# A change to a kernel

A Trainium2 kernel in raw Bass. Each change is traced through the code before it is run; then its result is given, and at the end why.

## The inputs

From the reference program:

~~~python
kernel_name = 'mk_xattn_ffn_d1_seqx_r4_3e3110'
~~~

The reference program's inputs, by name, type and shape:

~~~text
x: float32 [1, 2048, 256]
ctx_1024: float32 [1, 1601, 256]
L0_xattn_Wq: float32 [256, 256]
L0_xattn_bq: float32 [256]
L0_xattn_Wk: float32 [256, 256]
L0_xattn_bk: float32 [256]
L0_xattn_Wv: float32 [256, 256]
L0_xattn_bv: float32 [256]
L0_xattn_Wo: float32 [256, 256]
L0_xattn_bo: float32 [256]
L0_ffn_W_in: float32 [256, 1024]
L0_ffn_b_in: float32 [1024]
L0_ffn_W_out: float32 [1024, 256]
L0_ffn_b_out: float32 [256]
~~~

## The kernel

This version passes the check below. Parts that the changes do not touch are left out, as marked.

~~~python
import concourse.bass as bass
from concourse import mybir
from contextlib import ExitStack
import numpy as np
T = 2048
TC = 1601
D = 256
FF = 1024
NA, NB = 128, 16
NS, NG, NJ = 64, 16, 4
NM = 32
TOPK = int(2 * np.log(T))
AF = TC // NB
AP = 112
def shape_tables():
    a, b = np.arange(NA), np.arange(NB)
    F = np.zeros((NA, NS, 2))
# ... lines 18 to 55 left out
    out = {
# ... lines 57 to 62 left out
        "FR": np.tile(F.reshape(NA, NG, NJ, 2).transpose(2, 1, 3, 0).reshape(NS, 256), (2, 1)),
# ... lines 64 to 82 left out
def build(nc, x, ctx_in, wqT, wkT, wvT, wo, winT, wout, cols, rows, tab, turn, out, at):
    f32, bf16, f16 = mybir.dt.float32, mybir.dt.bfloat16, mybir.dt.float16
    ALU, ACT, AX = mybir.AluOpType, mybir.ActivationFunctionType, mybir.AxisListType
# ... lines 86 to 89 left out
    with es:
        SL = 4096
        arena = es.enter_context(nc.sbuf_tensor("arena", [128, 9 * SL], f32))
        def slot(n, cols=SL, skip=0):
            return arena[:, n * SL + skip:n * SL + skip + cols]
        xs = slot(0)
        cx = slot(1)
        xh = slot(2)
        xt = slot(3)
        BU = slot(4, 2048).rearrange("p (g c) -> p g c", g=NG)
        MIX = slot(4, 2048, 2048).rearrange("p (g c) -> p g c", g=NG)
        ct = slot(5)
        yn = slot(6)
        qt = slot(7)
        wraw = slot(8)
        H = arena[:, 1 * SL:5 * SL].rearrange("p (f t) -> p f t", f=8)
# ... lines 106 to 110 left out
        def sb(name, shape, dt=f32):
            return es.enter_context(nc.sbuf_tensor(name, shape, dt))
        tabs = sb("tabs", [128, NCONST])
        def tb(name, p=128):
# ... lines 115 to 127 stand in the diff
        rowv = sb("rowv", [128, 2 * D])
        scr = sb("scr", [128, 4, 1024])
        scr16 = scr[:].rearrange("p n c -> p (n c)").bitcast(mybir.dt.int16)\
                      .rearrange("p (n c two) -> p n c two", n=4, two=2)[:, :, :, 0]
        winq_t = scr[:, 3, :].bitcast(bf16).rearrange("p (f d) -> p f d", f=8)
        gram = scr[:, 0, 0:512].rearrange("p (g c) -> p g c", g=NG)
# ... lines 134 to 136 left out
        ins = sb("ins", [128, NM])
        wide = sb("wide", [128, 2, 512])
        sm = sb("sm", [128, 800])
        sq = [0]
        def small(n, p=128):
# ... lines 142 to 155 stand in the diff
        cand = scr[0:NB, 2, 0:256]
        left = scr[0:NB, 2, 256:256 + 128]
        left2 = scr[:, 2, 512:512 + 256]
# ... lines 159 to 161 left out
        ss1, ss2 = small(8), small(8)
        ym, hm, am, yb, hb = small(4), small(17), small(1), small(1), small(1)
        ysc, hsc, sc1, sc2 = small(1), small(1), small(8), small(1)
        a1, a2, a3 = small(1, 1), small(1, 1), small(1, 1)
# ... lines 166 to 182 stand in the diff
                 "yq_scale hhi_first hu_a hu_d hu_p hhi_ready hq_ready o_ready out_done ct_ready ones_ready rs2_ready pool_chain xt_a xt_d identb_ready").split()
        S = {n: sem(n) for n in names}
# ... lines 185 to 198 stand in the diff
        for i in range(0, 8, 2):
            order += [("TY", i), ("TY", i + 1), ("HT", 1 + i // 2)]
        order += [("AM1", 0), ("AM2", 0), ("HT", 5)]
        order += [("M1", i) for i in range(8)] + [("WG1", 0)] + [("M1", i) for i in range(8, 16)] + [("WG2", 0)]
        order += [("M1", i) for i in range(16, 32)] + [("HT", 6), ("HM1", 0), ("HM2", 0), ("HT", 7)]
        order += [("M2", i) for i in range(8)]
        nth = {u: n for n, u in enumerate(order)}
# ... lines 206 to 215 stand in the diff
            "WVO": lambda i: [(S["wvo_ready"], 1)],
            "BVO": lambda i: [(S["bvo_ready"], 1)],
            "UU": lambda i: [(S["ab_ready"], i + 1)],
# ... lines 219 to 230 stand in the diff
            "TR": lambda i: [(S["tr_a"], i + 1)],
            "IV": lambda i: [(S["x2_ready"], i + 1)],
            "TY": lambda i: [(S["yt_ready"], i + 1)],
            "AM1": lambda i: [(S["a1_ready"], 1)],
            "AM2": lambda i: [(S["ysc_ready"], 1)],
            "M1": lambda i: [(S["h_ready"], i + 1)],
            "HM1": lambda i: [(S["ha_ready"], 1)],
# ... lines 238 to 249 stand in the diff
            return h[:, n % 8, 1024 * (n // 8):1024 * (n // 8) + 1024]
        def rounded_by(n):
            by_dve, by_pool = sum(k <= n for k in DVE_ROUNDS), sum(k <= n for k in POOL_ROUNDS)
# ... lines 253 to 255 left out
        def bank(stage, i):
            return ps[:, nth[stage, i] % 8, :]
        def filled(eng, stage, i):
            eng.wait_ge(S["pe"], nth[stage, i] + 1)
        def take_bank(pe, stage, i):
            n = nth[stage, i]
            if n >= 8:
                prev, k = order[n - 8]
                for s, v in emptied[prev](k):
                    pe.wait_ge(s, v)
            return bank(stage, i)
        block = es.enter_context(nc.Block())
        @block.sync
        def _(sp):
            c3 = ctx_in[0].rearrange("(a b) d -> a (b d)", b=NB)
            n0, n1 = at["F"][1], at["IN0"][1]
            sp.dma_start(tabs[:, 0:n0], tab[:, 0:n0]).then_inc(S["ld_F"], 16)
# ... lines 273 to 279 stand in the diff
                sp.dma_start(xs[:, 1024 * i:1024 * i + 1024], x3[:, 1024 * i:1024 * i + 1024]).then_inc(ld_xs[i], 16)
            sp.dma_start(tabs[:, n0:n1], tab[:, n0:n1]).then_inc(S["ld_in"], 16)
            sp.dma_start(wvT_s, wvT.rearrange("(h p) n -> p h n", p=128)).then_inc(S["ld_wv"], 16)
            sp.dma_start(wo_s, wo.rearrange("(h p) n -> p h n", p=128)).then_inc(S["ld_wv"], 16)
            sp.dma_start(tabs[:, n1:NCONST], tab[:, n1:NCONST]).then_inc(S["ld_tab"], 16)
            sp.dma_start(wraw[:, 0:2048].rearrange("p (f d) -> p f d", f=8),
                         winT.rearrange("(f p) d -> p f d", p=128)).then_inc(S["ld_win"], 16)
            sp.dma_start(rowv[:], rows[0:1, :].to_broadcast([128, 2 * D])).then_inc(S["ld_row"], 16)
            sp.dma_start(BU.rearrange("p g c -> p (g c)"), turn).then_inc(S["ld_turn"], 16)
# ... lines 289 to 304 left out
        def _(pool):
# ... lines 306 to 311 left out
            g.memset(ones[:], 1.0).then_inc(S["ones_ready"], 1)
# ... lines 313 to 319 left out
            g.memset(wide[:], 0.0).then_inc(S["wide_zero"], 1)
            g.memset(MIX, 0.0).then_inc(S["nz_ready"], 1)
            pool.wait_ge(S["wide_zero"], 1)
# ... lines 323 to 328 left out
            g.tensor_copy(i4[:, :, 0, :], tb("IN0").rearrange("p (s r) -> p s r", r=2)).then_inc(S["ind_ready"], 1)
            pool.wait_ge(S["ind_ready"], 1)
            pool.wait_ge(S["ld_tab"], 16)
            g.tensor_copy(identb[:], tb("I")).then_inc(S["identb_ready"], 1)
            g.tensor_copy(before[:, 0, :], tb("LS"))
            g.tensor_copy(before[:, 1, :], tb("L")).then_inc(S["before_ready"], 1)
            pool.wait_ge(S["identb_ready"], 1)
            pool.wait_ge(S["before_ready"], 1)
            pool.wait_ge(S["bvo_ready"], 1)
            for i in VP_ACT:
                g.tensor_scalar(bias[:, 256 * i:256 * i + 256], bvo[:], tb("IND")[:, i:i + 1], None, ALU.mult).then_inc(S["bias_ready"], 1)
            for n, i in enumerate(VP_ACT):
                pool.wait_ge(S["bias_ready"], n + 1)
                pool.wait_ge(S["vc_a"], n + 1)
                g.tensor_tensor(xh[:, 256 * i:256 * i + 256], xh[:, 256 * i:256 * i + 256], bias[:, 256 * i:256 * i + 256], ALU.add)\
                 .then_inc(S["vh_p"], 1)
            x3 = xs.rearrange("p (b d) -> p b d", b=NB)
            pool.wait_ge(S["var_ready"], 5)
            q = slice(8, 12)
            chain(g.tensor_scalar(ve, mv[:, q, 1], 1e-5, None, ALU.add))
            chain(g.tensor_tensor(rs[:, q], ve, mhalf.to_broadcast([128, 4]), ALU.pow))
# ... lines 350 to 354 left out
            g.tensor_scalar(nmr[:, q], nmr[:, q], -1.0, None, ALU.mult).then_inc(S["rs2_ready"], 1)
            pool.wait_ge(S["rs2_ready"], 1)
            pool.wait_ge(S["ld_row"], 16)
            pool.wait_ge(S["yq_ready"], 4)
            g.tensor_tensor(x3, x3, rowv[:, D:2 * D].unsqueeze(1).to_broadcast([128, NB, D]), ALU.add).then_inc(S["x2b_ready"], 1)
            pool.wait_ge(S["hsc_ready"], 1)
            for n in POOL_ROUNDS:
                pool.wait_ge(S["hq_ready"], n - 3)
                g.tensor_scalar(scr[:, n % 4, :], piece(H, n), hsc, MAGIC, ALU.mult, ALU.add).then_inc(S["hu_p"], 1)
# ... lines 364 to 378 left out
        def _(act):
            a = nc.scalar
            linked = [0]
            def link(ins_):
                linked[0] += 1
                ins_.then_inc(S["act_link"], 1)
                act.wait_ge(S["act_link"], linked[0])
            act.wait_ge(S["pool_const"], 1)
            a.activation(warm[:, 0:1], one, ACT.Sqrt)
            for i in range(8):
                filled(act, "CD", i)
                a.copy(spread(ct, i % 2, i // 2), bank("CD", i).rearrange("p (b s r) -> p b s r", b=4, r=2)).then_inc(S["ct_ready"], 1)
# ... lines 391 to 393 left out
            def deviation_x(k):
                act.wait_ge(S["var_ready"], k + 1)
                a.activation(sd[:, 8 * k:8 * k + 8], mv[:, 8 * k:8 * k + 8, 1], ACT.Sqrt, bias=eps).then_inc(S["sd_ready"], 1)
            def normalise_x(k):
                act.wait_ge(S["rs_ready"], k + 1)
                for b in range(8 * k + 4, 8 * k + 8):
                    ins_ = a.activation(xh3[:, b, :], x3[:, b, :], ACT.Identity, bias=nmr[:, b:b + 1], scale=rs[:, b:b + 1])
                ins_.then_inc(S["xh_a"], 1)
            def x_spectrum(*units):
                for i in units:
                    filled(act, "XD", i)
                    a.copy(spread(xt, 0, i // 2), bank("XD", i).rearrange("p (b s r) -> p b s r", b=4, r=2)).then_inc(S["xt_a"], 1)
            def values(*units):
# ... lines 407 to 414 stand in the diff
            normalise_x(0)
            deviation_x(1)
            normalise_x(1)
            a.activation(warm[:, 0:1], one, ACT.Exp)
            x_spectrum(0, 2, 4, 6)
            win3 = wraw[:, 0:2048].rearrange("p (f d) -> p f d", f=8)
# ... lines 421 to 457 stand in the diff
            act.wait_ge(S["v16_ready"], 1)
            link(a.mul(negmx, v16[:, 0:1], -1.0))
# ... lines 460 to 468 stand in the diff
            for lag in (0, 1):
# ... lines 470 to 488 stand in the diff
                    filled(act, "TY", i)
                    a.copy(qt.rearrange("p (h t) -> p h t", h=2)[:, :, 256 * i:256 * i + 256],
                           bank("TY", i).rearrange("p (h t) -> p h t", h=2)).then_inc(S["yt_ready"], 1)
            def normalise(k):
                act.wait_ge(*(S["rs2_ready"], 1) if k == 2 else (S["rs_ready"], 4 if k == 3 else 3))
                for b in range(4 * k, 4 * k + ACT_SHARE[k]):
                    ins_ = a.activation(y3[:, b, :], x3[:, b, :], ACT.Identity, bias=nmr[:, b:b + 1], scale=rs[:, b:b + 1])
                ins_.then_inc(S["y_a"], 1)
            def turned(i):
                filled(act, "TR", i)
                a.copy(ct[:, 512 * i:512 * i + 512], bank("TR", i)).then_inc(S["tr_a"], 1)
            def deviation(lo, hi):
                act.wait_ge(S["var_ready"], hi + 2)
                a.activation(sd[:, 4 * lo:4 * hi], mv[:, 4 * lo:4 * hi, 1], ACT.Sqrt, bias=eps).then_inc(S["sd_ready"], 1)
# ... lines 503 to 524 left out
            for n in range(32):
                c, f = n // 8, n % 8
                filled(act, "M1", n)
                a.activation(H[:, f, 512 * c:512 * c + 512], bank("M1", n), ACT.Gelu,
                             bias=colv[:, 6 + f:7 + f], scale=sc1[:, f:f + 1]).then_inc(S["h_ready"], 1)
# ... lines 530 to 546 left out
        def _(dve):
            v = nc.vector
            linked = [0]
            def link(ins_):
                linked[0] += 1
                ins_.then_inc(S["dve_link"], 1)
                dve.wait_ge(S["dve_link"], linked[0])
            x3 = xs.rearrange("p (b d) -> p b d", b=NB)
            xh3 = xh.rearrange("p (b d) -> p b d", b=NB)
            def vproj(*units):
                for i in units:
                    filled(dve, "VP", i)
                    v.scalar_tensor_tensor(out=xh[:, 256 * i:256 * i + 256], in0=bvo[:], scalar=tb("IND")[:, i:i + 1],
                                           in1=bank("VP", i)[:, 0:256], op0=ALU.mult, op1=ALU.add).then_inc(S["vh_ready"], 1)
            def normalise_x(k):
                dve.wait_ge(S["sd_ready"], k + 1)
                reciprocal_root(v, 8 * k, 8 * k + 8, link, v.reciprocal(rs[:, 8 * k:8 * k + 8], sd[:, 8 * k:8 * k + 8])).then_inc(S["rs_ready"], 1)
                for b in range(8 * k, 8 * k + 4):
# ... lines 565 to 572 stand in the diff
                    for b in range(4 * i, 4 * i + 4):
                        ins_ = v.bn_stats(st[:, b, :], x3[:, b, :])
                    if i % 2:
                        link(ins_)
                        for b in range(4 * i - 4, 4 * i + 4):
                            ins_ = v.bn_aggr(mv[:, b, :], st[:, b, :])
                        ins_.then_inc(S["var_ready"], 1)
# ... lines 580 to 585 left out
            def weighted(*units):
                for i in units:
                    h, c = i % 2, i // 2
                    filled(dve, "KP", i)
                    v.scalar_tensor_tensor(out=qt[:, h * 2048 + c * 512:h * 2048 + c * 512 + 512], in0=indr[:, 512 * c:512 * c + 512],
                                           scalar=ucol[:, h:h + 1], in1=bank("KP", i), op0=ALU.mult, op1=ALU.add)\
                     .then_inc(S["qt_ready"], 1)
# ... lines 593 to 595 left out
                    v.tensor_copy(spread(xt, 1, k // 2), bank("XD", k).rearrange("p (b s r) -> p b s r", b=4, r=2))\
                     .then_inc(S["xt_d"], 1)
            dve.wait_ge(S["u_ready"], 1)
# ... lines 599 to 604 left out
            wou3 = wraw[:, 2048:4096].rearrange("p (f d) -> p f d", f=8)
            link(v.tensor_reduce(wx, win3, AX.X, ALU.max, apply_absolute_value=True))
            link(v.tensor_scalar(wx, wx, 1e-8, None, ALU.max))
# ... lines 608 to 662 stand in the diff
            link(v.match_replace(left, m16[:, 0:8], tm, TAKEN))
# ... lines 664 to 669 stand in the diff
            link(v.match_replace(left2, v16[:, 0:8], bc, TAKEN))
            v.max(v16[:, 8:16], left2).then_inc(S["v16_ready"], 1)
            dve.wait_ge(S["v16_ready"], 1)
            dve.wait_ge(S["shift_ready"], 1)
            last_v = v16[:, TOPK - 1:TOPK]
            link(v.tensor_scalar(eq[:, 16:32], m32[:, 16:32], last_v, None, ALU.is_equal))
            with nc.allow_low_precision(reason="a count of at most 16"):
                v.reduce_sum(eqrow[:], eq[:, 16:32], AX.X).then_inc(S["eq_ready"], 1)
# ... lines 678 to 683 left out
            v.tensor_scalar(thr, bank("EQ", 0)[:, 0:2], neq, -1.0, ALU.subtract, ALU.mult).then_inc(S["pre_ready"], 1)
            dve.wait_ge(S["pre_ready"], 1)
            for k in range(2):
                half = slice(16 * k, 16 * k + 16)
                ins_ = v.scalar_tensor_tensor(out=tied[:, half], in0=pre[:, half], scalar=thr[:, k:k + 1], in1=eq[:, half],
# ... lines 689 to 691 left out
            dve.wait_ge(S["wide_zero"], 1)
            dve.wait_ge(S["ex_ready"], 1)
# ... lines 694 to 700 stand in the diff
            for lag in (2, 3):
                for j in range(NJ):
                    ins_ = v.tensor_scalar(kernel_rows(j, lag), spectrum_rows(j, lag), rz[32 * j:32 * j + 32], None, ALU.mult)
# ... lines 704 to 711 stand in the diff
            def statistics(k):
                for i in (2 * k, 2 * k + 1):
# ... lines 714 to 717 left out
                    for b in (2 * i, 2 * i + 1):
                        ins_ = v.bn_stats(st[:, b, :], x3[:, b, :])
                link(ins_)
                for b in range(4 * k, 4 * k + 4):
                    ins_ = v.bn_aggr(mv[:, b, :], st[:, b, :])
                ins_.then_inc(S["var_ready"], 1)
# ... lines 724 to 728 left out
            def normalise(k):
                for b in range(4 * k + ACT_SHARE[k], 4 * k + 4):
                    ins_ = v.tensor_scalar(y3[:, b, :], x3[:, b, :], mv[:, b, 0:1], rs[:, b:b + 1], ALU.subtract, ALU.mult)
                ins_.then_inc(S["y_d"], 1)
# ... lines 733 to 777 left out
            for n in range(16):
# ... lines 779 to 787 left out
                for k in ((0, 2),) if n < 15 else ((0, 1), (1, 1)):
                    dve.wait_ge(S["h_ready"], 2 * n + k[0] + k[1])
                    ins_ = v.tensor_reduce(hm[:, n + k[0]:n + k[0] + 1], H[:, f + k[0]:f + k[0] + k[1], 512 * c:512 * c + 512],
# ... lines 791 to 828 left out
        def _(pe):
            t = nc.tensor
            F = tb("F")
            def done(ins_):
                ins_.then_inc(S["pe"], 1)
# ... lines 834 to 841 left out
            for i in range(8):
# ... lines 843 to 846 left out
                for k in range(4):
                    b = 4 * bq + k
                    last = t.matmul(o[:, 128 * k:128 * k + 128], cx[0:AP, 256 * b + 128 * h:256 * b + 128 * h + 128],
# ... lines 850 to 861 stand in the diff
                for k in range(2):
                    last = t.matmul(o[:, h:h + 1], wqT_s[:, k, 128 * h:128 * h + 128], colv[:, k:k + 1], start=(k == 0), stop=(k == 1))
            done(last)
            def weigh(*units):
                for i in units:
                    h, c = i % 2, i // 2
                    o = take_bank(pe, "KP", i)
                    for k in range(2):
                        last = t.matmul(o, wqk[:, k, 128 * h:128 * h + 128], ct[:, 2048 * k + 512 * c:2048 * k + 512 * c + 512],
                                        start=(k == 0), stop=(k == 1))
                    done(last)
            def x_forward(*units):
                for i in units:
                    bq, h = i // 2, i % 2
                    if h == 0:
                        pe.wait_ge(S["xh_a" if bq % 2 else "xh_d"], bq // 2 + 1)
# ... lines 878 to 883 left out
            def vproj(*units):
                for i in units:
                    o = take_bank(pe, "VP", i)
                    for k in range(2):
# ... lines 888 to 908 stand in the diff
                for k in range(2):
# ... lines 910 to 984 stand in the diff
            o = take_bank(pe, "EQ", 0)
            for k in range(2):
# ... lines 987 to 990 left out
            for part, kernel_ in enumerate(("ER", "EI")):
                pe.wait_ge(S["wn_ready"], part + 1)
                for x in range(4):
# ... lines 994 to 1007 stand in the diff
                    pe.wait_ge(S["vh_ready"], by_dve(4 * q + 3))
                    pe.wait_ge(S["vh_p"], by_act(4 * q + 3))
                    pe.wait_ge(S["mix_a"], 1)
                    pe.wait_ge(S["mix_d"], 1)
                    o = take_bank(pe, "OO", i)
                    for m in range(4):
                        g = 4 * q + m
                        last = t.matmul(o[:, 128 * m:128 * m + 128], xh[:, 256 * g + 128 * h:256 * g + 128 * h + 128], MIX[:, g, :],
                                        start=True, stop=True)
                    done(last)
            def turn(i):
                o = take_bank(pe, "TR", i)
                for m in range(2):
                    for h in range(2):
                        c0 = 2048 * h + 128 * (2 * i + m)
                        last = t.transpose(o[:, 256 * m + 128 * h:256 * m + 128 * h + 128], cx[:, c0:c0 + 128], tb("I"))
                done(last)
# ... lines 1025 to 1041 stand in the diff
            turn(1)
            for i in range(6):
                inverse(i)
# ... lines 1045 to 1154 left out
~~~

## The check

Each version is built for the chip and then run in the instruction-level simulator with its race detector on. The run must end, and the outputs must be finite and agree with the reference within bounds. A version can fail by a data race, a semaphore race, a deadlock, NaN or inf, wrong values, a read of memory that it has not written, or a refusal by the build. The simulator fills memory that was never written with NaN and refuses most reads of bytes that still belong to an earlier tile. The race detector takes semaphore waits and drains, with what follows from them, as order. Queue order serves between TensorE's matmuls and transposes, except in the row-tile case below; on another engine it does not order a compute instruction's write after an earlier compute instruction's read, whatever the distance. It also counts as data races, when nothing orders them, two engines on one PSUM bank and 32-partition quadrant, reads included; two matmuls from different row tiles of one tiling mode into one bank and quadrant; and two Pool instructions in which different Q7 cores both read or both write the same 16 partitions, the cores being counted from each operand's start partition. A wait on an engine's compute instruction covers its earlier compute instructions. Most reads of SBUF or PSUM bytes last written under another tensor's name are refused, padding included.

## Change 1, to the kernel above

~~~diff
--- before.py
+++ after.py
@@ -115,13 +115,16 @@
             return tabs[0:p, at[name][0]:at[name][1]]
         def tb3(name):
             return tb(name).rearrange("p (g c) -> p g c", g=NG)
-        wqT_s, wkT_s, wvT_s, wo_s = (slot(6, 512, 512 * i).rearrange("p (h n) -> p h n", h=2) for i in range(4))
+        wkT_s, wvT_s, wo_s = (slot(6, 512, 2048 + 512 * i).rearrange("p (h n) -> p h n", h=2) for i in range(3))
+        wqT_s = slot(6, 514, 3584 - 2).rearrange("p (h n) -> p h n", h=2)
+        bias = slot(6, 2048)
         wqk, wvo = sb("wqk", [128, 2, D]), sb("wvo", [128, 2, D])
         indr = sb("indr", [128, 2048])
-        vbc = sb("vbc", [128, 2, 128])
+        meanT = sb("meanT", [NB, 129])
+        before = sb("before", [128, 2, 128], bf16)
+        eqrow = sb("eqrow", [128, 1], bf16)
         bvo = sb("bvo", [128, D])
-        bkb = slot(6, 256, 2048).rearrange("p (h n) -> p h n", h=2)
-        bvb = slot(6, 256, 2304).rearrange("p (h n) -> p h n", h=2)
+        bvb = sb("bvb", [128, 2, 128])
         winq = sb("winq", [128, 2, FF], bf16)
         woutq = sb("woutq", [128, 8, D], f16)
         colv = sb("colv", [128, 14])
@@ -142,14 +145,13 @@
             sq[0] += n
             return sm[0:p, sq[0] - n:sq[0]]
         eps, one, posM, negM, mhalf, ve = *(small(1) for _ in range(5)), small(4)
-        ucol, bqbk, csum, cshift = small(2), small(1), small(1), small(1)
+        ucol, vcol, csum, bqbk, zsum = small(2), small(2), small(2), small(2), small(1)
         st = small(96).rearrange("p (b k) -> p b k", b=NB)
         mv = small(32).rearrange("p (b k) -> p b k", b=NB)
         sd, rs, nt, nmr = small(16), small(16), small(16), small(16)
         warm = small(2)
         ab, m32, ex, sel, eq, tied, pre = small(16), small(32), small(32), small(32), small(32), small(32), small(32)
-        crow = small(16, 1)
-        thr = small(2)
+        crow, thr = small(16, 1), small(2)
         negmx, zr, rz, neq = (small(1) for _ in range(4))
         m16 = small(16, NB)
         v16, exv, eqv = small(16), small(16), small(16)
@@ -166,17 +168,13 @@
         ones = sb("ones", [128, 128])
         inv = sb("inv", [1, 128])
         identb = sb("identb", [128, 128], bf16)
-        before = sb("before", [128, 2, 128], bf16)
-        eqrow = sb("eqrow", [128, 1], bf16)
-        bias = slot(6)
-        meanT = sb("meanT", [NB, 129])
         ps = es.enter_context(nc.psum_tensor("ps", [128, 8, 512], f32))
         def sem(name):
             return es.enter_context(nc.semaphore(name))
         names = ("ld_F ld_in ld_turn ld_wqk ld_tab ld_wv ld_win ld_wout ld_col ld_row "
                  "pe dve_link act_link pool_const ind_ready ind0_ready x2b_ready nz_ready "
-                 "xh_a xh_d qt_ready wqk_ready u_ready qc_ready bkb_ready cb_ready ss1_ready ss2_ready win_ready winr_ready woutr_ready woutq_ready before_ready bias_ready vc_a vh_p wvo_ready bvo_ready bvb_ready gram_a gram_d ab_ready own_ready "
-                 "mean_ready shift_ready wide_zero cand_ready v16_ready ex_ready eq_ready pre_ready rz_ready wn_ready "
+                 "xh_a xh_d qt_ready wqk_ready u_ready v_ready bq_ready z_ready cb_ready before_ready bias_ready vc_a vh_p rz_ready ss1_ready ss2_ready win_ready winr_ready woutr_ready woutq_ready wvo_ready bvo_ready bvb_ready gram_a gram_d ab_ready own_ready "
+                 "mean_ready shift_ready wide_zero cand_ready v16_ready ex_ready eq_ready pre_ready wn_ready "
                  "vh_ready mix_a mix_d os_a os_d tr_a x2_ready sd_ready "
                  "var_ready rs_ready y_a y_d yt_ready am_ready a1_ready ysc_ready winq_ready "
                  "wom_ready wg_ready rf_ready yu_ready yhi_ready yq_ready h_ready hm_ready ha_ready hsc_ready "
@@ -185,14 +183,13 @@
         ld_ctx = [sem(f"ld_ctx{i}") for i in range(4)]
         ld_xs = [sem(f"ld_x{i}") for i in range(4)]
         order = []
-        order += [("HT", 0)] + [("CD", i) for i in range(8)] + [("GG", 0), ("SU", 0)] + [("KP", i) for i in range(4)]
-        order += [("XD", i) for i in range(4)] + [("KP", 4), ("KP", 5)] + [("XD", i) for i in range(4, 8)] + [("KP", 6), ("KP", 7)]
-        order += [("SM", 0), ("WVO", 0), ("CB", 0), ("BVO", 0)]
-        order += [("GR", 0), ("GR", 1), ("GR", 2), ("GR", 3), ("UU", 0), ("VP", 0), ("UU", 1), ("IN", 0), ("VP", 1), ("IN", 1)]
-        order += [("VP", 2), ("TM", 0), ("TN", 0), ("VP", 3), ("ME", 0), ("BC", 0), ("VP", 4), ("VP", 5), ("EQ", 0)]
-        order += [("VP", 6), ("VP", 7), ("EE", 0), ("WB", 0), ("WB", 1), ("VP", 8), ("VP", 9)]
-        order += [("OO", 0), ("VP", 10), ("OO", 1), ("VP", 11), ("OO", 2), ("OO", 3), ("VP", 12), ("VP", 13)]
-        order += [("OO", 4), ("VP", 14), ("OO", 5), ("VP", 15), ("OO", 6), ("OO", 7), ("TR", 0), ("TR", 1)]
+        order += [("HT", 0)] + [("CD", i) for i in range(8)] + [("GG", 0), ("GG", 1), ("SU", 0)] + [("KP", i) for i in range(4)]
+        order += [("XD", i) for i in range(4)] + [("KP", 4), ("KP", 5)] + [("XD", i) for i in range(4, 8)]
+        order += [("WVO", 0), ("BVO", 0), ("GR", 0), ("GR", 1), ("KP", 6), ("KP", 7), ("UU", 0), ("GR", 2), ("SZ", 0), ("VP", 0)]
+        order += [("UU", 1), ("IN", 0), ("WB", 0), ("IN", 1), ("WB", 1), ("VP", 1), ("TM", 0), ("VP", 2), ("VP", 3), ("BC", 0)]
+        order += [("ME", 0), ("VP", 4), ("VP", 5), ("EQ", 0), ("VP", 6), ("VP", 7), ("EE", 0), ("VP", 8), ("VP", 9), ("VP", 10)]
+        order += [("OO", 0), ("VP", 11), ("OO", 1), ("VP", 12), ("OO", 2), ("VP", 13), ("OO", 3), ("VP", 14), ("OO", 4), ("VP", 15)]
+        order += [("OO", 5), ("OO", 6), ("OO", 7), ("TR", 0), ("TR", 1)]
         for i in range(6):
             order += [("IV", i), ("TR", i + 2)]
         order += [("IV", 6), ("IV", 7)]
@@ -206,10 +203,9 @@
         emptied = {
             "HT": lambda i: [],
             "CD": lambda i: [(S["ct_ready"], i + 1)],
-            "GG": lambda i: [(S["wqk_ready"], 1)],
+            "GG": lambda i: [(S["v_ready"], i + 1)],
             "SU": lambda i: [(S["u_ready"], 1)],
-            "SM": lambda i: [(S["qc_ready"], 1)],
-            "CB": lambda i: [(S["cb_ready"], 1)],
+            "SZ": lambda i: [(S["cb_ready"], 1)],
             "XD": lambda i: [(S["xt_a" if i % 2 == 0 else "xt_d"], i // 2 + 1)],
             "KP": lambda i: [(S["qt_ready"], i + 1)],
             "GR": lambda i: [(S["gram_a"], i + 1), (S["gram_d"], i + 1)],
@@ -219,12 +215,11 @@
             "VP": lambda i: [(S["vc_a"], by_act(i))] if i in VP_ACT else [(S["vh_ready"], by_dve(i))],
             "IN": lambda i: [(S["own_ready"], i + 1)],
             "ME": lambda i: [(S["shift_ready"], 1)],
-            "TN": lambda i: [(S["mean_ready"], 1)],
             "EE": lambda i: [(S["mix_a"], 1), (S["mix_d"], 1)],
             "WG1": lambda i: [(S["wg_ready"], 1)],
             "WG2": lambda i: [(S["rf_ready"], 1)],
             "WB": lambda i: [(S["winq_ready"], i + 1)],
-            "TM": lambda i: [(S["cand_ready"], 1)],
+            "TM": lambda i: [(S["mean_ready"], 1)],
             "BC": lambda i: [(S["v16_ready"], 1)],
             "EQ": lambda i: [(S["pre_ready"], 1)],
             "OO": lambda i: [(S["os_a" if i % 2 == 0 else "os_d"], i // 2 + 1)],
@@ -238,12 +233,14 @@
             "HM2": lambda i: [(S["hsc_ready"], 1)],
             "M2": lambda i: [(S["o_ready"], i + 1)],
         }
-        VP_ACT = (1, 2, 3, 4, 5, 11, 13, 15)
+        ACT_SHARE = (2, 3, 3, 2)
+        VP_ACT = (1, 2, 3, 4, 5, 6, 7)
         def by_act(i):
             return sum(k <= i for k in VP_ACT)
         def by_dve(i):
             return i + 2 - by_act(i)
-        ACT_SHARE = (2, 3, 3, 2)
+        HALVES = (slice(0, 12), slice(12, 16))
+        GRAMS = (slice(0, 8), slice(8, 12), slice(12, 16))
         DVE_ROUNDS = (0, 1, 3, 7, 11)
         POOL_ROUNDS = (5, 9, 13)
         def piece(h, n):
@@ -273,7 +270,7 @@
             for i in range(4):
                 sp.dma_start(cx[0:AP, 1024 * i:1024 * i + 1024], c3[:, 1024 * i:1024 * i + 1024]).then_inc(ld_ctx[i], 16)
             sp.dma_start(colv[:], cols).then_inc(S["ld_col"], 16)
-            for w_s, w in ((wqT_s, wqT), (wkT_s, wkT)):
+            for w_s, w in ((wqT_s[:, :, 0:D], wqT), (wkT_s, wkT)):
                 sp.dma_start(w_s, w.rearrange("(h p) n -> p h n", p=128)).then_inc(S["ld_wqk"], 16)
             x3 = x[0].rearrange("(a b) d -> a (b d)", b=NB)
             for i in range(4):
@@ -407,8 +404,11 @@
                 for i in units:
                     filled(act, "VP", i)
                     a.copy(xh[:, 256 * i:256 * i + 256], bank("VP", i)[:, 0:256]).then_inc(S["vc_a"], 1)
-            filled(act, "GG", 0)
-            a.copy(wqk[:].rearrange("p h n -> p (h n)"), bank("GG", 0)).then_inc(S["wqk_ready"], 1)
+            for h in range(2):
+                filled(act, "GG", h)
+                a.copy(wqk[:, h, :], bank("GG", h)[:, 0:D]).then_inc(S["wqk_ready"], 1)
+            for h in range(2):
+                a.copy(vcol[:, h:h + 1], bank("GG", h)[:, D:D + 1]).then_inc(S["v_ready"], 1)
             deviation_x(0)
             filled(act, "SU", 0)
             a.copy(ucol, bank("SU", 0)[:, 0:2]).then_inc(S["u_ready"], 1)
@@ -421,37 +421,36 @@
             wou3 = wraw[:, 2048:4096].rearrange("p (f d) -> p f d", f=8)
             act.wait_ge(S["ss1_ready"], 1)
             for f in range(8):
-                if f == 4:
-                    filled(act, "SM", 0)
-                    o = bank("SM", 0)
-                    a.mul(vbc[:], o[:, 0:2].unsqueeze(2).to_broadcast([128, 2, 128]), 1.0 / D)
-                    a.mul(bqbk, o[:, 2:3], float(TC) / D).then_inc(S["qc_ready"], 1)
+                if f == 2:
                     filled(act, "WVO", 0)
                     a.copy(wvo[:].rearrange("p h n -> p (h n)"), bank("WVO", 0)).then_inc(S["wvo_ready"], 1)
+                if f == 4:
+                    filled(act, "BVO", 0)
+                    a.copy(bvo[:], bank("BVO", 0)[:, 0:D]).then_inc(S["bvo_ready"], 1)
                 ins_ = a.activation(win3[:, f, :], win3[:, f, :], ACT.Identity, bias=posM, scale=ss1[:, f:f + 1])
             ins_.then_inc(S["winr_ready"], 1)
-            filled(act, "BVO", 0)
-            a.copy(bvo[:], bank("BVO", 0)[:, 0:D]).then_inc(S["bvo_ready"], 1)
+            def gram_rows(i):
+                filled(act, "GR", i)
+                n = GRAMS[i].stop - GRAMS[i].start
+                for j in (0, 1):
+                    q = slice(32 * j, 32 * j + 32)
+                    ins_ = a.copy(gram[q, GRAMS[i], :],
+                                  bank("GR", i)[:, 0:64 * n].rearrange("p (g c) -> p g c", g=n)[q, :, q])
+                ins_.then_inc(S["gram_a"], 1)
+            gram_rows(0)
+            gram_rows(1)
             act.wait_ge(S["winr_ready"], 1)
             a.activation(winq_t, win3, ACT.Identity, bias=negM).then_inc(S["win_ready"], 1)
-            for i in range(4):
-                filled(act, "GR", i)
-                for j in (0, 1):
-                    q = slice(32 * j, 32 * j + 32)
-                    ins_ = a.copy(gram[q, 4 * i:4 * i + 4, :],
-                                  bank("GR", i).rearrange("p (g c) -> p g c", g=4)[q, :, q])
-                ins_.then_inc(S["gram_a"], 1)
-                if i == 0:
-                    act.wait_ge(S["ss2_ready"], 1)
-                for f in ((0, 1), (2, 3), (4, 5, 6, 7), ())[i]:
-                    ins_ = a.activation(wou3[:, f, :], wou3[:, f, :], ACT.Identity, bias=posM, scale=ss2[:, f:f + 1])
-                    if f == 7:
-                        ins_.then_inc(S["woutr_ready"], 1)
-            values(1, 2)
-            filled(act, "TN", 0)
-            a.copy(meanT[:, 1:129], bank("TN", 0)[0:NB, 0:128])
-            a.copy(meanT[:, 0:1], bank("TN", 0)[0:NB, 127:128]).then_inc(S["mean_ready"], 1)
-            values(3)
+            act.wait_ge(S["ss2_ready"], 1)
+            for f in range(8):
+                if f == 4:
+                    gram_rows(2)
+                ins_ = a.activation(wou3[:, f, :], wou3[:, f, :], ACT.Identity, bias=posM, scale=ss2[:, f:f + 1])
+            ins_.then_inc(S["woutr_ready"], 1)
+            for i in range(2):
+                filled(act, "WB", i)
+                a.copy(winq[:, i, :], bank("WB", i).bitcast(bf16)).then_inc(S["winq_ready"], 1)
+            values(1, 2, 3)
             filled(act, "ME", 0)
             a.copy(m32, bank("ME", 0)[:, 0:32]).then_inc(S["shift_ready"], 1)
             values(4)
@@ -460,9 +459,11 @@
             a.activation(exv[:, 0:TOPK], v16[:, 0:TOPK], ACT.Exp, bias=negmx, accum_out=zr)
             act.wait_ge(S["shift_ready"], 1)
             a.activation(ex, m32, ACT.Exp, bias=negmx).then_inc(S["ex_ready"], 1)
-            values(5)
+            values(5, 6, 7)
+            def centred(f):
+                return a.activation(woutq[:, f:f + 2, :], wou3[:, f:f + 2, :], ACT.Identity, bias=negM)
             act.wait_ge(S["woutr_ready"], 1)
-            a.activation(woutq[:, 0:4, :], wou3[:, 0:4, :], ACT.Identity, bias=negM)
+            centred(0)
             filled(act, "EE", 0)
             act.wait_ge(S["nz_ready"], 1)
             act.wait_ge(S["rz_ready"], 1)
@@ -470,19 +471,15 @@
                 for j in range(NJ):
                     ins_ = a.mul(kernel_rows(j, lag), spectrum_rows(j, lag), rz[32 * j:32 * j + 32])
             ins_.then_inc(S["mix_a"], 1)
-            for i in range(2):
-                filled(act, "WB", i)
-                a.copy(winq[:, i, :], bank("WB", i).bitcast(bf16)).then_inc(S["winq_ready"], 1)
             for i in range(0, 8, 2):
                 filled(act, "OO", i)
                 a.copy(spectrum(0, i // 2), bank("OO", i).rearrange("p (s b r) -> p b s r", b=NB, r=2)).then_inc(S["os_a"], 1)
                 if i == 0:
-                    values(11)
-                    a.activation(woutq[:, 4:8, :], wou3[:, 4:8, :], ACT.Identity, bias=negM).then_inc(S["woutq_ready"], 1)
+                    centred(2)
+                    centred(4)
                 if i == 2:
-                    values(13)
+                    centred(6).then_inc(S["woutq_ready"], 1)
                 if i == 4:
-                    values(15)
                     a.activation(warm[:, 0:1], one, ACT.Sqrt)
             def transposed(k):
                 for i in (2 * k, 2 * k + 1):
@@ -565,8 +562,8 @@
                     ins_ = v.tensor_scalar(xh3[:, b, :], x3[:, b, :], mv[:, b, 0:1], rs[:, b:b + 1], ALU.subtract, ALU.mult)
                 ins_.then_inc(S["xh_d"], 1)
             dve.wait_ge(S["ld_col"], 16)
-            v.tensor_copy(bkb, colv[:, 0:2].unsqueeze(2).to_broadcast([128, 2, 128])).then_inc(S["bkb_ready"], 1)
-            v.tensor_copy(bvb, colv[:, 4:6].unsqueeze(2).to_broadcast([128, 2, 128])).then_inc(S["bvb_ready"], 1)
+            v.tensor_copy(wqT_s[:, :, D:D + 1], colv[:, 2:4].unsqueeze(2)).then_inc(S["bq_ready"], 1)
+            v.tensor_copy(bvb[:], colv[:, 4:6].unsqueeze(2).to_broadcast([128, 2, 128])).then_inc(S["bvb_ready"], 1)
             def statistics_x(*chunks):
                 for i in chunks:
                     dve.wait_ge(ld_xs[i], 16)
@@ -608,55 +605,62 @@
             link(v.reciprocal(ss1, wx))
             v.tensor_scalar(ss1, ss1, 127.0, None, ALU.mult).then_inc(S["ss1_ready"], 1)
             x_spectrum(5, 7)
-            weighted(6, 7)
-            filled(dve, "CB", 0)
-            dve.wait_ge(S["qc_ready"], 1)
-            link(v.reduce_sum(csum, bank("CB", 0)[:, 0:NB], AX.X))
-            link(v.tensor_tensor(cshift, csum, bqbk, ALU.add))
-            v.tensor_scalar(crow, ones[0:1, 0:NB], cshift[0:1], None, ALU.mult).then_inc(S["cb_ready"], 1)
             dve.wait_ge(S["ld_wout"], 16)
             link(v.tensor_reduce(wom, wou3, AX.X, ALU.max, apply_absolute_value=True))
             link(v.tensor_scalar(wom, wom, 1e-8, None, ALU.max))
             v.tensor_reduce(wg, wom, AX.X, ALU.max).then_inc(S["wom_ready"], 1)
             link(v.reciprocal(ss2, wom))
             v.tensor_scalar(ss2, ss2, 127.0, None, ALU.mult).then_inc(S["ss2_ready"], 1)
-            dve.wait_ge(S["bvo_ready"], 1)
-            dve.wait_ge(S["ld_tab"], 16)
-            dve.wait_ge(S["ld_row"], 16)
+            link(v.reduce_sum(csum, ct.rearrange("p (h t) -> p h t", h=2)[:, :, 0:32:2], AX.X))
+            dve.wait_ge(S["v_ready"], 2)
+            v.tensor_tensor(csum, csum, vcol, ALU.mult)
+            link(v.scalar_tensor_tensor(out=bqbk, in0=colv[:, 0:2], scalar=float(TC), in1=colv[:, 2:4], op0=ALU.mult, op1=ALU.mult))
+            link(v.tensor_tensor(csum, csum, bqbk, ALU.add))
+            v.reduce_sum(zsum, csum, AX.X).then_inc(S["z_ready"], 1)
             def gram_rows(i):
                 filled(dve, "GR", i)
+                n = GRAMS[i].stop - GRAMS[i].start
                 for j in (2, 3):
-                    q = slice(32 * j, 32 * j + 32)
-                    ins_ = v.tensor_copy(gram[q, 4 * i:4 * i + 4, :],
-                                         bank("GR", i).rearrange("p (g c) -> p g c", g=4)[q, :, q])
+                    q, c = slice(32 * j, 32 * j + 32), slice(32 * j - 64, 32 * j - 32)
+                    ins_ = v.tensor_copy(gram[q, GRAMS[i], :],
+                                         bank("GR", i)[:, 0:64 * n].rearrange("p (g c) -> p g c", g=n)[q, :, c])
                 ins_.then_inc(S["gram_d"], 1)
             def powers(h):
-                gs, n = (slice(0, 12), 12) if h == 0 else (slice(12, 16), 4)
+                gs, n = HALVES[h], HALVES[h].stop - HALVES[h].start
                 filled(dve, "UU", h)
                 link(v.tensor_tensor(pr1[:, gs], bank("UU", h)[:, 0:32 * n].rearrange("p (g c) -> p g c", g=n), tb3("U")[:, gs], ALU.mult))
                 link(v.tensor_reduce(ab[:, gs], pr1[:, gs], AX.X, ALU.add))
+            def weighted_powers(h):
+                gs, n = HALVES[h], HALVES[h].stop - HALVES[h].start
                 v.tensor_tensor(pr2[:, gs], tb3("P")[:, gs], ab[:, gs].unsqueeze(2).to_broadcast([128, n, 32]), ALU.mult)\
                  .then_inc(S["ab_ready"], 1)
             def owned(h):
-                gs, n = (slice(0, 12), 12) if h == 0 else (slice(12, 16), 4)
+                gs, n = HALVES[h], HALVES[h].stop - HALVES[h].start
                 filled(dve, "IN", h)
                 p = slice(64 * h, 64 * h + 64)
                 o = own[p, 0:32 * n]
                 link(v.tensor_tensor(o.rearrange("s (g c) -> s g c", g=n), bank("IN", h)[p, 0:32 * n].rearrange("s (g c) -> s g c", g=n),
                                      tb("G")[p, gs].unsqueeze(2).to_broadcast([NS, n, NM]), ALU.mult))
                 v.tensor_reduce(ins[p, :], o.rearrange("s (g c) -> s c g", g=n), AX.X, ALU.add).then_inc(S["own_ready"], 1)
+            dve.wait_ge(S["ld_tab"], 16)
             gram_rows(0)
             gram_rows(1)
+            weighted(6, 7)
+            powers(0)
             gram_rows(2)
-            gram_rows(3)
-            powers(0)
+            weighted_powers(0)
+            filled(dve, "SZ", 0)
+            v.tensor_scalar(crow, bank("SZ", 0)[0:1, 0:NB], 1.0 / D, None, ALU.mult).then_inc(S["cb_ready"], 1)
+            powers(1)
+            weighted_powers(1)
+            owned(0)
+            owned(1)
+            dve.wait_ge(S["bvo_ready"], 1)
+            dve.wait_ge(S["ld_row"], 16)
             vproj(0)
             dve.wait_ge(S["vh_ready"], 1)
             v.scalar_tensor_tensor(out=xh[:, 0:256], in0=rowv[:, 0:D], scalar=tb("BO"), in1=xh[:, 0:256],
                                    op0=ALU.mult, op1=ALU.add).then_inc(S["vh_ready"], 1)
-            powers(1)
-            owned(0)
-            owned(1)
             filled(dve, "TM", 0)
             tm = bank("TM", 0)[0:NB, 0:128]
             link(v.max(m16[:, 0:8], tm))
@@ -664,6 +668,8 @@
             link(v.max(m16[:, 8:16], left))
             v.tensor_tensor(cand.rearrange("p (k i) -> p k i", k=NB), m16.unsqueeze(1).to_broadcast([NB, NB, NB]),
                             tb("DK", NB).rearrange("p (k i) -> p k i", k=NB), ALU.mult).then_inc(S["cand_ready"], 1)
+            v.tensor_copy(meanT[:, 1:129], tm)
+            v.tensor_copy(meanT[:, 0:1], tm[:, 127:128]).then_inc(S["mean_ready"], 1)
             filled(dve, "BC", 0)
             bc = bank("BC", 0)[:, 0:256]
             link(v.max(v16[:, 0:8], bc))
@@ -694,7 +700,6 @@
             for part in range(2):
                 v.tensor_tensor(wide_rows(part), windows(sel), windows(ex), ALU.mult).then_inc(S["wn_ready"], 1)
             v.reciprocal(rz, zr).then_inc(S["rz_ready"], 1)
-            vproj(6, 7)
             filled(dve, "EE", 0)
             dve.wait_ge(S["nz_ready"], 1)
             dve.wait_ge(S["rz_ready"], 1)
@@ -704,8 +709,8 @@
             ins_.then_inc(S["mix_d"], 1)
             vproj(8, 9, 10)
             for i in range(1, 8, 2):
-                if i == 5:
-                    vproj(12, 14)
+                if i < 7:
+                    vproj(*((11,), (12, 13), (14, 15))[i // 2])
                 filled(dve, "OO", i)
                 v.tensor_copy(spectrum(1, i // 2), bank("OO", i).rearrange("p (s b r) -> p b s r", b=NB, r=2)).then_inc(S["os_d"], 1)
             y3 = yn.rearrange("p (b d) -> p b d", b=NB)
@@ -850,12 +855,12 @@
                                     F[0:AP, :], start=True, stop=True)
                 done(last)
             pe.wait_ge(S["ld_wqk"], 32)
-            o = take_bank(pe, "GG", 0)
+            pe.wait_ge(S["bq_ready"], 1)
             for h in range(2):
+                o = take_bank(pe, "GG", h)
                 for k in range(2):
-                    last = t.matmul(o[:, 256 * h:256 * h + 256], wkT_s[:, k, 128 * h:128 * h + 128], wqT_s[:, k, :],
-                                    start=(k == 0), stop=(k == 1))
-            done(last)
+                    last = t.matmul(o[:, 0:D + 1], wkT_s[:, k, 128 * h:128 * h + 128], wqT_s[:, k, :], start=(k == 0), stop=(k == 1))
+                done(last)
             pe.wait_ge(S["ld_col"], 16)
             o = take_bank(pe, "SU", 0)
             for h in range(2):
@@ -888,21 +893,12 @@
                         c0 = 2048 * k + 128 * i
                         last = t.matmul(o[:, 0:256], ct[:, c0:c0 + 128], wvo[:, k, :], start=(k == 0), stop=(k == 1))
                     done(last)
-            pe.wait_ge(S["wqk_ready"], 1)
+            pe.wait_ge(S["wqk_ready"], 2)
             pe.wait_ge(S["ct_ready"], 8)
             weigh(0, 1, 2, 3)
             x_forward(0, 1, 2, 3)
             weigh(4, 5)
             x_forward(4, 5, 6, 7)
-            weigh(6, 7)
-            pe.wait_ge(S["bkb_ready"], 1)
-            o = take_bank(pe, "SM", 0)
-            for h in range(2):
-                for k in range(2):
-                    t.matmul(o[:, h:h + 1], wkT_s[:, k, 128 * h:128 * h + 128], colv[:, 2 + k:3 + k], start=(k == 0), stop=(k == 1))
-            for k in range(2):
-                last = t.matmul(o[:, 2:3], bkb[:, k, :], colv[:, 2 + k:3 + k], start=(k == 0), stop=(k == 1))
-            done(last)
             pe.wait_ge(S["ld_wv"], 32)
             o = take_bank(pe, "WVO", 0)
             for h in range(2):
@@ -910,75 +906,80 @@
                     last = t.matmul(o[:, 256 * h:256 * h + 256], wvT_s[:, k, 128 * h:128 * h + 128], wo_s[:, k, :],
                                     start=(k == 0), stop=(k == 1))
             done(last)
-            pe.wait_ge(S["qc_ready"], 1)
-            o = take_bank(pe, "CB", 0)
-            for k in range(2):
-                last = t.matmul(o[:, 0:NB], vbc[:, k, :], ct[:, 2048 * k:2048 * k + 32:2], start=(k == 0), stop=(k == 1))
-            done(last)
             pe.wait_ge(S["bvb_ready"], 1)
             o = take_bank(pe, "BVO", 0)
             for k in range(2):
                 last = t.matmul(o[:, 0:D], bvb[:, k, :], wo_s[:, k, :], start=(k == 0), stop=(k == 1))
             done(last)
-            pe.wait_ge(S["ld_tab"], 16)
             pe.wait_ge(S["xt_a"], 4)
             pe.wait_ge(S["xt_d"], 4)
             def gramian(i):
-                pe.wait_ge(S["qt_ready"], 2 * i + 2)
+                pe.wait_ge(S["qt_ready"], (4, 6, 8)[i])
                 o = take_bank(pe, "GR", i)
-                for m in range(4):
-                    g = 4 * i + m
+                for g in range(16)[GRAMS[i]]:
+                    m = g - GRAMS[i].start
                     for k in range(2):
-                        c0 = 2048 * k + 128 * g
-                        last = t.matmul(o[:, 128 * m:128 * m + 128], qt[:, c0:c0 + 128], xt[:, c0:c0 + 128],
-                                        start=(k == 0), stop=(k == 1))
+                        for j in (0, 64):
+                            c0 = 2048 * k + 128 * g + j
+                            last = t.matmul(o[j:j + 64, 64 * m:64 * m + 64], qt[:, c0:c0 + 64], xt[:, c0:c0 + 64],
+                                            start=(k == 0), stop=(k == 1))
                 done(last)
-            def second_step(i):
-                pe.wait_ge(S["gram_a"], i + 1)
-                pe.wait_ge(S["gram_d"], i + 1)
-                for g in range(4 * i, 4 * i + 4):
-                    c0 = 32 * (g % 12)
-                    last = t.matmul(bank("UU", i // 3)[:, c0:c0 + 32], BU[:, g, :], gram[:, g, :], start=True, stop=True)
-                return last
+            def second_step(h):
+                pe.wait_ge(S["gram_a"], h + 2)
+                pe.wait_ge(S["gram_d"], h + 2)
+                o = take_bank(pe, "UU", h)
+                for g in range(16)[HALVES[h]]:
+                    m = g - HALVES[h].start
+                    for j in (0, 64):
+                        last = t.matmul(o[j:j + 64, 32 * m:32 * m + 32], BU[j:j + 64, g, j:j + 64], gram[j:j + 64, g, :],
+                                        start=True, stop=True)
+                done(last)
             gramian(0)
             gramian(1)
+            weigh(6, 7)
             pe.wait_ge(S["ld_turn"], 16)
-            take_bank(pe, "UU", 0)
             second_step(0)
             gramian(2)
-            second_step(1)
-            gramian(3)
-            done(second_step(2))
+            pe.wait_ge(S["z_ready"], 1)
+            o = take_bank(pe, "SZ", 0)
+            done(t.matmul(o[0:1, 0:NB], zsum, ones[:, 0:NB], start=True, stop=True))
             pe.wait_ge(S["wvo_ready"], 1)
             vproj(0)
-            take_bank(pe, "UU", 1)
-            done(second_step(3))
+            second_step(1)
             def sum_bins(h):
-                gs, n = (slice(0, 12), 12) if h == 0 else (slice(12, 16), 4)
+                gs, n = HALVES[h], HALVES[h].stop - HALVES[h].start
+                pe.wait_ge(S["ld_tab"], 16)
                 pe.wait_ge(S["ab_ready"], h + 1)
                 o = take_bank(pe, "IN", h)
                 done(t.matmul(o[64 * h:64 * h + 64, 0:32 * n], tb("J"), pr2[:, gs].rearrange("p g c -> p (g c)"), start=True, stop=True))
+            def turn_weights(h):
+                pe.wait_ge(S["identb_ready"], 1)
+                pe.wait_ge(S["win_ready"], 1)
+                o = take_bank(pe, "WB", h).bitcast(bf16)
+                for f in range(8):
+                    last = t.transpose(o[:, 128 * f:128 * f + 128], winq_t[:, f, 128 * h:128 * h + 128], identb[:])
+                done(last)
             sum_bins(0)
+            turn_weights(0)
+            sum_bins(1)
+            turn_weights(1)
             vproj(1)
-            sum_bins(1)
-            vproj(2)
             pe.wait_ge(S["cb_ready"], 1)
-            for twin in ("TM", "TN"):
-                o = take_bank(pe, twin, 0)[0:NB, 0:128]
-                t.matmul(o, crow, ones[0:1, :], start=True, stop=False)
-                pe.wait_ge(S["own_ready"], 2)
-                for r in range(2):
-                    last = t.matmul(o, ins[:, r:NM:2], tb("FR")[:, 128 * r:128 * r + 128], start=False, stop=(r == 1))
-                done(last)
-            vproj(3)
+            o = take_bank(pe, "TM", 0)[0:NB, 0:128]
+            t.matmul(o, crow, ones[0:1, :], start=True, stop=False)
+            pe.wait_ge(S["own_ready"], 2)
+            for r in range(2):
+                last = t.matmul(o, ins[:, r:NM:2], tb("FR")[:, 128 * r:128 * r + 128], start=False, stop=(r == 1))
+            done(last)
+            vproj(2, 3)
+            pe.wait_ge(S["cand_ready"], 1)
+            o = take_bank(pe, "BC", 0)
+            done(t.matmul(o[:, 0:256], ones[0:NB, :], cand, start=True, stop=True))
             pe.wait_ge(S["mean_ready"], 1)
             o = take_bank(pe, "ME", 0)
             for k in range(2):
                 last = t.matmul(o[:, 16 * k:16 * k + 16], meanT[:, k:k + 128], tb("I", NB)[:, 0:NB], start=True, stop=True)
             done(last)
-            pe.wait_ge(S["cand_ready"], 1)
-            o = take_bank(pe, "BC", 0)
-            done(t.matmul(o[:, 0:256], ones[0:NB, :], cand, start=True, stop=True))
             vproj(4, 5)
             pe.wait_ge(S["before_ready"], 1)
             pe.wait_ge(S["eq_ready"], 1)
@@ -994,14 +995,7 @@
                     last = t.matmul(o[:, 384 - 128 * x:512 - 128 * x], wide[:, part, 128 * x:128 * x + 128], tb(kernel_),
                                     start=(part == 0 and x == 0), stop=(part == 1 and x == 3))
             done(last)
-            pe.wait_ge(S["identb_ready"], 1)
-            pe.wait_ge(S["win_ready"], 1)
-            for h in range(2):
-                o = take_bank(pe, "WB", h).bitcast(bf16)
-                for f in range(8):
-                    last = t.transpose(o[:, 128 * f:128 * f + 128], winq_t[:, f, 128 * h:128 * h + 128], identb[:])
-                done(last)
-            vproj(8, 9)
+            vproj(8, 9, 10)
             def attend(*units):
                 for i in units:
                     q, h = i // 2, i % 2
@@ -1025,17 +1019,10 @@
             def inverse(i):
                 pe.wait_ge(S["tr_a"], i + 1)
                 done(t.matmul(take_bank(pe, "IV", i), tb("FT"), ct[:, 512 * i:512 * i + 512], start=True, stop=True))
-            attend(0)
-            vproj(10)
-            attend(1)
-            vproj(11)
-            attend(2, 3)
-            vproj(12, 13)
-            attend(4)
-            vproj(14)
-            attend(5)
-            vproj(15)
-            attend(6, 7)
+            for i in range(5):
+                attend(i)
+                vproj(11 + i)
+            attend(5, 6, 7)
             pe.wait_ge(S["os_a"], 4)
             pe.wait_ge(S["os_d"], 4)
             turn(0)
~~~

### Trace

1. Inventory, in the diff's order.
   - Slot 6: `wkT_s, wvT_s, wo_s` move to skip 2048 + 512*i. `wqT_s` becomes 514 columns at skip 3582. `bias` shrinks to 2048 columns. `bkb` and `vbc` go, and `bvb` gets its own tensor.
   - Small columns: `vcol`, `csum`, `bqbk` of 2 columns and `zsum` of 1; `cshift` goes.
   - Semaphores: `v_ready`, `bq_ready`, `z_ready` are new; `qc_ready`, `bkb_ready` go.
   - `order`/`emptied`: GG splits in two, SM/CB/TN are removed, SZ is added, GR becomes three units, and WB moves earlier.
   - Share tables: `VP_ACT` becomes 1..7; `HALVES` and `GRAMS` are new.
   - SP: the weight DMA targets `wqT_s[:, :, 0:D]`.
   - ACT: copies of wqk and vcol, gram rows, WB copies, and woutq in four parts.
   - DVE: writes the bq column, computes zsum, and copies TM into meanT.
   - PE: GG is 257 wide; GR and UU run in 64-blocks.

2. Slot 6 layout, by columns. `slot(n, cols, skip)` returns `n * SL + skip` up to `+ cols`. With i = 0, 1, 2, `wkT_s` is 2048..2560, `wvT_s` is 2560..3072 and `wo_s` is 3072..3584 (ends exclusive). `wqT_s = slot(6, 514, 3584 - 2)` is 3582..4096. `bias` is 0..2048. Do the four weights fit in 2048 columns? 3 * 512 + 514 = 2050, two too many. Columns 3582 and 3583 therefore belong to both `wo_s` and `wqT_s`.

3. Which elements are those? `wo_s` as (h n) with n = 256 puts h = 1, n = 254 and 255 at 3582 and 3583. `wqT_s` with n = 257 puts h = 0, n = 0 and 1 there; its column D lies at 3838 for h = 0 and 4095 for h = 1. The DMA into `wqT_s[:, :, 0:D]` writes 3582..3838 and 3839..4095, so it does write both shared columns, on all 128 partitions. The DMA into `wo_s` writes them as well.

4. Does anything order the two DMAs? SP issues `sp.dma_start(w_s, ...).then_inc(S["ld_wqk"], 16)` for wqT first. Then come wkT, four xs loads, a tabs load, the wvT load, and `sp.dma_start(wo_s, ...).then_inc(S["ld_wv"], 16)`. These lines stand consecutively with no `wait_ge` among them. The Trainium skill's DMA page says that a later DMA on the same queue is not ordered against an earlier one's writes and that only the completion semaphore orders them. The writes to columns 3582 and 3583 are thus unordered: a write-write race.

5. Is the read side guarded? PE waits `ld_wqk` for 32 and `bq_ready` for 1, then GG reads `wqT_s[:, k, :]`, where k = 0 includes those columns. Nothing there waits on `ld_wv`, and SP does not wait for PE before loading wo. So the wo DMA may write while or before GG reads: a second race. BVO and WVO wait `ld_wv` for 32 and read `wo_s`. Were wo's bytes to land before GG, wqk columns 0 and 1 would also be wrong.

6. The bq column: DVE copies `colv[:, 2:4]` into columns 3838 and 4095 after `ld_col`. The wq DMA leaves these two columns alone and wo stops at 3584. GG waits `bq_ready`. This part is sound.

7. `bias` against the weights: Pool writes 256*i for i = 1..7, so 256..2048, below wkT. The two do not meet, and `bvo_ready` is waited on besides.

8. Bank numbering: HT 0, CD 1–8, GG 9–10, SU 11, KP0–3 12–15, XD0–3 16–19, KP4–5 20–21, XD4–7 22–25, WVO 26, BVO 27, GR0 28, GR1 29, KP6–7 30–31, UU0 32, GR2 33, SZ 34, VP0 35, UU1 36, IN0 37, WB0 38, IN1 39, WB1 40, VP1 41, TM 42. The PE code issues them in that order. XD1 (17) waits `v_ready` 1 for GG0, which follows both wqk copies on ACT. SZ (34) waits on WVO. Could a cycle close through WB0? It needs `win_ready`, which ACT raises after gram rows 0 and 1; the ACT copy of WB comes after gram rows 2, which needs GR2 (33), issued earlier. No cycle appears here.

9. GR units: GRAMS is 8, 4, 4 groups, so GR0 uses 8 * 64 = 512 columns, one bank. GR0 needs KP chunks 0 and 1, hence `qt_ready` 4; GR1 needs 6 and GR2 needs 8: `(4, 6, 8)[i]`. Output partitions j..j+64 hold columns q for j = 0, 1 on ACT, and 32j - 64 for j = 2, 3 on DVE. ACT touches quadrants 0 and 1, DVE quadrants 2 and 3, so the two do not share bank × quadrant.

10. UU uses row tiles 0 and 64 in one bank, but the outputs `o[j:j + 64, ...]` lie on different quadrants. The conflict rule names one bank and one quadrant, so it does not apply.

11. zsum chain: `csum` is multiplied by `vcol` without a link, then bqbk is linked; that wait covers the earlier instruction before the add reads csum. DVE's read of `ct` follows earlier `filled(dve, "KP", ...)` calls, whose matmuls came after `ct_ready` 8.

12. The sum of `sm` columns cannot be formed because some allocation lines are left out; growth is 4 columns. The bvb/vbc exchange is level in bytes.

13. Weighing. Steps 3 and 4 give an overlap of two columns written by two DMAs with no wait between them, certain on any schedule; step 5 adds an unordered write and read of the same bytes. A wrong result is possible from the same cause but comes later than the detector's report. No build refusal was found. The forecast is a data race over columns 3582–3583 of slot 6.

Verdict before the run: it fails with a data race (chance of passing: 4 in 100).

### Result

The version failed with a data race.

~~~text
RaceCondition: Single-core race (core 0)
WRITE(arena) without proper synchronization with prior op WRITE(arena) that updates ld_wqk to 16, but this WRITE only waited on ld_wqk >= 0. Both are SDMA packets (numbered per (queue, engine) ring, over the whole run, in the order their producers registered them): prior is packets on HWDGE queue of SP (qSPDynamicHW) engines 0,1,2,3,4,5,6,7,8,9,10,11,12,13,14,15 (#6 on engine 0); current is packets on HWDGE queue of SP (qSPDynamicHW) engines 0,1,2,3,4,5,6,7,8,9,10,11,12,13,14,15 (#14 on engine 0): same ring (engine 0), but no packet from #6 up to (not including) #14 carries DMB or WB, and a bi [cut]
Prior Instruction I-58 :  SP DMACopy out=[dt.float32@arena_set+28158:[[36864, 128], [257, 2], [1, 256]]] in=[dt.float32@wqT_dram_set:[[256, 128], [32768, 2], [1, 256]]] queue=qSPDynamicHW mode=Copy oob_is_err=True cce_op=AluOpType.bypass single_packet=False ant_dge_precooked=True  update:S[ld_wqk]+=16
Current Instruction I-66 :  SP DMACopy out=[dt.float32@arena_set+27648:[[36864, 128], [256, 2], [1, 256]]] in=[dt.float32@wo_dram_set:[[256, 128], [32768, 2], [1, 256]]] queue=qSPDynamicHW mode=Copy oob_is_err=True cce_op=AluOpType.bypass single_packet=False ant_dge_precooked=True  update:S[ld_wv]+=16
~~~

## Trying a fix

Steps 2 to 4 found it: offset 28158 (`wqT_s`, I-58) is 24576 + 3582, while 27648 (`wo_s`, I-66) runs to column 3584, unordered on the same ring. The message is cut. The repair needs disjoint weight columns; extra waits would leave bytes overwritten.

~~~diff
--- before.py
+++ after.py
@@ -116,5 +116,5 @@
         def tb3(name):
             return tb(name).rearrange("p (g c) -> p g c", g=NG)
-        wkT_s, wvT_s, wo_s = (slot(6, 512, 2048 + 512 * i).rearrange("p (h n) -> p h n", h=2) for i in range(3))
+        wkT_s, wvT_s, wo_s = (slot(6, 512, 2046 + 512 * i).rearrange("p (h n) -> p h n", h=2) for i in range(3))
         wqT_s = slot(6, 514, 3584 - 2).rearrange("p (h n) -> p h n", h=2)
         bias = slot(6, 2048)
~~~

The weights now fill 2046..2558, 2558..3070, 3070..3582 and 3582..4096, without overlap. The new risk is `bias`, whose last two columns meet `wkT_s`. Pool writes them only after `bvo_ready`, which follows BVO on PE and therefore GG, the last printed reader of `wkT_s`. No space is added. What remains is a fault that the early race hid, such as an unseen wait for `ones` before SZ; the recounted bank order shows none. Chance of passing: 84 in 100.

The patched version passed the check.

The pass confirms that 2046..3582 and 3582..4096 keep the loads apart in the simulator; a chip was not tried. It cures the fault, with no wait added and no part of the change lost. `bias` and `wkT_s` now share columns 2046 and 2047 in turn, ordered by `bvo_ready`. "extra waits would leave bytes overwritten" is too broad: if SP waited for GG and SU, which both read `wqT_s`, before loading wo, sharing would be safe. The bank order cannot show whether PE waits for `ones` before SZ: no such wait is printed, any that exists stands on left-out lines, and the pass shows only that the order suffices in the simulator. No other printed place needs mending.

## Why change 1 failed

The rule comes from the Trainium skill's DMA page: the same engine or queue does not order two DMAs' writes; the first one's completion semaphore does. Before the change no wait was needed, since the four weights had 512 columns each, in 0 to 2048.

A chip is exposed too: the last write to land decides the two columns. If wo lands after wq and before GG reads, wqk is wrong, and if it does so before SU reads, `ucol` is wrong; if wq lands last, wvo and `bvo` are wrong.

The trace in hindsight. Steps 2 to 4 decided it and hold. Step 5's last sentence leaves out a condition: wo's bytes must land after wq's, since otherwise wq's bytes replace them before GG reads. Step 5 also leaves out SU, which reads the same two columns of `wqT_s` with h = 0 and k = 0 and is not ordered against the wo load either. Step 5's second race, wo's write against GG's read of `wqT_s`, is not named by the message; it follows from the printed lines, and the patched version does not have it, since `wo_s` ends where `wqT_s` begins. Step 7's finding that `bias` and the weights do not meet no longer holds after the patch, and its other ground, `bvo_ready`, now carries the case. Step 11's appeal to earlier `filled(dve, "KP", ...)` calls rests on left-out lines; printed before that read is `x_spectrum(5, 7)`, whose XD units PE also issues after its wait for `ct_ready` 8. The patched version keeps the changed bank order, Gram blocks and zsum chain, and its pass supports steps 8 to 11 in the simulator only. Step 12's open total of `sm` columns brought no refusal.

To carry over. When a change packs several DMA targets that compute instructions read, as here, into one arena slot and widens one of them, add up the start and end column of each, and treat any overlap on shared partitions as a race unless the second load is issued after waits or explicit drains that cover the first load's full completion count and the first buffer's readers and other writers. A wait on readers that themselves waited for that count covers the count and those readers.
